# A change to a kernel

A Trainium2 kernel in raw Bass. Each change is traced through the code before it is run; then its result is given, and at the end why.

## The inputs

From the reference program:

~~~python
kernel_name = 'mk_decoder_postln_d4_seqx_r8_5be4a2'
~~~

The reference program's inputs, by name, type and shape:

~~~text
x: float32 [4, 256, 128]
ctx_1024: float32 [4, 512, 128]
mask_BxS2_bf1: bool [4, 512]
L0_attn_mask: int32 [1, 1, 256, 256]
L0_attn_w_kvc: float32 [128, 128]
L0_attn_b_kvc: float32 [128]
L0_attn_w_kvu: float32 [128, 256]
L0_attn_b_kvu: float32 [256]
L0_attn_w_qc: float32 [128, 32]
L0_attn_b_qc: float32 [32]
L0_attn_w_qu: float32 [32, 128]
L0_attn_b_qu: float32 [128]
L0_attn_w_o: float32 [128, 128]
L0_attn_b_o: float32 [128]
L0_xattn_g_x: float32 [128]
L0_xattn_b_x: float32 [128]
L0_xattn_g_l: float32 [128]
L0_xattn_b_l: float32 [128]
L0_xattn_w_q: float32 [128, 512]
L0_xattn_w_kv: float32 [128, 1024]
L0_xattn_w_out: float32 [512, 128]
L0_xattn_g_o: float32 [128]
L0_xattn_b_o: float32 [128]
L0_ffn_Wg: float32 [128, 8]
L0_ffn_bg: float32 [8]
L0_ffn_We: float32 [8, 128, 128]
L0_ffn_be: float32 [8, 128]
L1_attn_Wq: float32 [128, 128]
L1_attn_Wk: float32 [128, 128]
L1_attn_Wv: float32 [128, 128]
L1_attn_Wo: float32 [128, 128]
L1_attn_lambda_q1: float32 [4]
L1_attn_lambda_k1: float32 [4]
L1_attn_lambda_q2: float32 [4]
L1_attn_lambda_k2: float32 [4]
L1_attn_subln_g: float32 [8]
L1_xattn_Wq_w: float32 [128, 128]
L1_xattn_Wq_b: float32 [128]
L1_xattn_Wk_w: float32 [128, 128]
L1_xattn_Wk_b: float32 [128]
L1_xattn_Wv_w: float32 [128, 128]
L1_xattn_Wv_b: float32 [128]
L1_ffn_Wqkv: float32 [6, 128, 3072]
L1_ffn_q_scale: float32 [6, 64]
L1_ffn_k_scale: float32 [6, 64]
L1_ffn_Wo: float32 [6, 1024, 128]
L1_ffn_ln_g: float32 [6, 128]
L1_ffn_ln_b: float32 [6, 128]
L1_ffn_W1: float32 [6, 128, 682]
L1_ffn_b1: float32 [6, 682]
L1_ffn_W2: float32 [6, 341, 128]
L1_ffn_b2: float32 [6, 128]
L2_attn_Wq: float32 [128, 128]
L2_attn_bq: float32 [128]
L2_attn_Wk: float32 [128, 128]
L2_attn_bk: float32 [128]
L2_attn_Wv: float32 [128, 128]
L2_attn_bv: float32 [128]
L2_attn_Wp: float32 [8, 8]
L2_xattn_w_cq: float32 [128]
L2_xattn_b_cq: float32 []
L2_xattn_w_c: float32 [128]
L2_xattn_b_c: float32 []
L2_xattn_w_q: float32 [128]
L2_xattn_b_q: float32 []
L2_xattn_W_l: float32 [128, 512]
L2_xattn_b_l: float32 [128]
L2_ffn_Wg: float32 [128, 8]
L2_ffn_bg: float32 [8]
L2_ffn_W1: float32 [8, 128, 512]
L2_ffn_b1: float32 [8, 512]
L2_ffn_W2: float32 [8, 512, 128]
L2_ffn_b2: float32 [8, 128]
L3_attn_Wq: float32 [128, 128]
L3_attn_bq: float32 [128]
L3_attn_Wk: float32 [128, 128]
L3_attn_bk: float32 [128]
L3_attn_Wv: float32 [128, 128]
L3_attn_bv: float32 [128]
L3_attn_Wp: float32 [128, 128]
L3_attn_bp: float32 [128]
L3_xattn_Wv: float32 [128, 128]
L3_xattn_Wk: float32 [128, 128]
L3_xattn_Wq: float32 [128, 128]
L3_xattn_Wo: float32 [128, 128]
L3_xattn_bo: float32 [128]
L3_ffn_ln_g: float32 [128]
L3_ffn_ln_b: float32 [128]
L3_ffn_Wr: float32 [128, 7]
L3_ffn_W1: float32 [7, 128, 512]
L3_ffn_W3: float32 [7, 128, 512]
L3_ffn_W2: float32 [7, 512, 128]
L3_ffn_W1s: float32 [128, 512]
L3_ffn_W3s: float32 [128, 512]
L3_ffn_W2s: float32 [512, 128]
~~~

## The kernel

This version passes the check below. Parts that the changes do not touch are left out, as marked.

~~~python
from contextlib import ExitStack
import numpy as np
import concourse.bass as bass
from concourse import mybir
F32 = mybir.dt.float32
BF16 = mybir.dt.bfloat16
I32 = mybir.dt.int32
U32 = mybir.dt.uint32
U8 = mybir.dt.uint8
ALU = mybir.AluOpType
ACT = mybir.ActivationFunctionType
AX = mybir.AxisListType
P = 128
D = 128
B = 4
S = 256
# ... lines 17 to 21 left out
STRIP = 32
# ... lines 23 to 31 left out
    def done(self, name, turn=0):
        return self.sem, turn * len(self.names) + self.place[name]
# ... lines 34 to 38 left out
    of = chip.lasting.get(name)
# ... lines 40 to 55 left out
def tail_dve(nc, eng, chip, t, dve, pool, turn, addend, residual, seq=None, of=""):
# ... lines 57 to 72 left out
def tail_pool(nc, eng, chip, t, dve, pool, turn, of=""):
# ... lines 74 to 100 left out
PAIR = 2
STRIPS = 4
class Count:
# ... lines 104 to 106 left out
        self.before, self.by = self.value, by
# ... lines 108 to 111 left out
    def landed(self):
        self.value += 16
        return self.sem, 16
    def of(self, k):
        return self.sem, self.before + self.by * (k + 1)
class Named:
    def __init__(self, count, names):
        self.count, self.names, self.turn = count, list(names), 0
        self.place = {n: k for k, n in enumerate(self.names)}
        assert len(self.place) == len(self.names)
    def end(self, name):
        assert self.names[self.turn] == name, (self.names[self.turn], name)
        self.turn += 1
        return self.count.one()
    def done(self, name):
        return self.count.of(self.place[name])
def counted(chip, name, by=1):
    if name not in chip.counts:
        chip.counts[name] = Count(chip.stay.enter_context(chip.nc.semaphore(name)))
    return chip.counts[name].begin(by)
def stepped(chip, name, names):
    return Named(counted(chip, name), names)
LAG = 4
MISC = 7
class Strips:
    def __init__(self, nc, chip, ctx, label, NH, NK, turn_at=None):
        sb = lambda n, s, dt=F32: ctx.enter_context(nc.sbuf_tensor(f"{label}_{n}", s, dt))
        count = lambda n, by=1: counted(chip, f"heads_{n}", by)
        self.NH, self.NK, self.KT, self.hd = NH, NK, NK // P, D // NH
        self.G, self.J = NH // STRIPS, NK // S
        self.GP, self.U = self.G // 2, 2 * self.J
        self.last = self.U - 1
        assert self.U == self.KT
        G, J = self.G, self.J
        self.q, self.k = sb("q", [P, G, B, S]), sb("k", [P, G, B, NK])
        self.v = sb("v", [P, B, self.KT, 16, STRIP])
        self.nm = sb("nm", [P, B, self.GP, QT, 2 * STRIPS])
        self.shift = sb("shift", [2 * STRIPS, 2, S])
# ... lines 150 to 156 stand in the diff
        self.scoredT, self.exped = count("scoredT"), count("exped")
        self.summed, self.copied = count("summed"), count("copied")
        self.headed, self.inverted, self.attended = count("headed"), count("inverted"), count("attended")
        self.crossed, self.uncrossed = count("crossed"), count("uncrossed")
        self.projected = count("projected")
        self.turn_at = turn_at
        self.close_at = G + 5 if turn_at is None else turn_at + 1
        self.slots = (B - 1) * G + self.close_at + 3
        self.misc = {}
        for b in range(B):
            for m in range(self.GP):
                self.misc[b * G + 2 * m + 2, self.last] = ("shift", b, m)
                self.misc[b * G + 2 * m + 7, 0] = ("heads", b, m)
            if turn_at is not None:
                self.misc[b * G + turn_at, 0] = ("turn", b, 0)
                self.misc[b * G + turn_at + 1, self.last] = ("out", b, 0)
        assert len(self.misc) == B * (2 * self.GP + (0 if turn_at is None else 2))
        self.order = [self.misc[at] for at in sorted(self.misc)]
    def pair(self, b, g, u):
        return (b * self.G + g) * self.U + u
    def bank(self, b, g, u, i):
        return (2 * self.pair(b, g, u) + i) % 3
    def quad(self, u):
        return u // 2, STRIPS // 2 * (u % 2), STRIPS // 2 * (1 - u % 2)
    def group(self, t):
        return t // self.G, t % self.G
    def here(self, t):
# ... lines 184 to 208 stand in the diff
        sp.wait_ge(*h.shifted.of(n))
        if n:
            sp.wait_ge(*h.shift_in.of(n - 1))
        sp.dma_start(h.q[h.hd:P:STRIP, 2 * m:2 * m + 2, b, :], h.shift[:, n % 2, :]).then_inc(*h.shift_in.landed())
        if between is not None:
            between(n)
    sp.wait_ge(*h.shift_in.of(B * h.GP - 1))
def strips_pad(nc, eng, h):
    nc.gpsimd.memset(h.q[:, :, 0:PAIR, :], 0.0).then_inc(*h.padded_q.one())
    nc.gpsimd.memset(h.v[:, :, :, :, 9:STRIP], 0.0)
    nc.gpsimd.memset(h.v[:, :, :, :, 8:9], 1.0).then_inc(*h.v_padded.one())
    nc.gpsimd.memset(h.q[:, :, PAIR:B, :], 0.0).then_inc(*h.padded_q.one())
def strips_pad_keys(nc, chip, h, i):
    n = PAIR * h.NK // 512
    for x in range(n):
        keys = h.k[:, :, PAIR * i:PAIR * i + PAIR, :].rearrange("p g b n -> p g (b n)")[:, :, 512 * x:512 * (x + 1)]
        last = nc.scalar.activation(keys, fp(chip.ones).unsqueeze(1).to_broadcast([P, h.G, 512]), ACT.Copy)
    last.then_inc(*h.padded_k.one())
def strips_pe(nc, eng, chip, h, vhead, v_ready, mask=None, early=None, late=None, ahead={}):
    ps = chip.ps
    n_of = lambda b, g, u, i: 2 * h.pair(b, g, u) + i
# ... lines 230 to 237 stand in the diff
        b, g = h.group(t)
        n = 2 * h.pair(b, g, u) + i
        if i == 0 and u == 0 and g % 2 == 0:
            eng.wait_ge(*h.shift_in.of(b * h.GP + g // 2))
        if n >= 3:
            eng.wait_ge(*h.exped.of(n - 3))
    def masks(slot, u):
        if h.here(slot):
            for i in range(2):
                scores_free(slot, u, i)
                nc.tensor.matmul(ps[:, h.bank(*h.group(slot), u, i), :], chip.ident_b[:, :],
                                 mask[0].rearrange("p t k -> p (t k)"), start=True, stop=False)
        if h.here(slot - LAG):
            for i in range(2):
                scoresT_free(slot - LAG, u, i)
                nc.tensor.matmul(ps[:, 3 + h.bank(*h.group(slot - LAG), u, i), :], chip.ident_b[:, :], mask[1].rearrange("p t k -> p (t k)"), start=True, stop=False)
    def scores(t, u, i, p):
        (b, g), (j, _, s0) = h.group(t), h.quad(u)
        s, bank = s0 + i, h.bank(b, g, u, i)
        if p == 0 and mask is None:
            scores_free(t, u, i)
        qt, key = (p, 0) if h.J == 1 else (j, p * S)
        strip = slice(STRIP * s, STRIP * s + STRIP)
        out = nc.tensor.matmul(ps[:, bank, p * S:(p + 1) * S], h.q[strip, g, b, qt * P:(qt + 1) * P], h.k[strip, g, b, key:key + S],
                               start=mask is None, stop=mask is None or p == 1, tile_position=(STRIP * s, 0))
        if p == 1:
            out.then_inc(*h.scored.one())
    def scoresT(t, u, i, p):
# ... lines 266 to 274 left out
        strip = slice(STRIP * s, STRIP * s + STRIP)
        out = nc.tensor.matmul(ps[:, 3 + h.bank(b, g, u, i), p * S:(p + 1) * S], h.k[strip, g, b, kt * P:(kt + 1) * P], h.q[strip, g, b, :],
                               start=mask is None, stop=mask is None or p == 1, tile_position=(STRIP * s, 0))
        if p == 1:
            out.then_inc(*h.scoredT.one())
    def values(t, kt):
# ... lines 281 to 287 left out
        for s in range(STRIPS):
            at = STRIP * s
            last = nc.tensor.matmul(ps[at:at + STRIP, 6, 0:S], h.v[:, b, kt, vhead(STRIPS * g + s), :],
# ... lines 291 to 294 left out
    def shift(b, m):
        eng.wait_ge(*h.maxed.of(2 * h.pair(b, 2 * m + 1, h.last) + 1))
        for qt in range(QT):
            last = nc.tensor.transpose(ps[0:2 * STRIPS, MISC, qt * P:(qt + 1) * P], h.nm[:, b, m, qt, :], chip.ident[:, :])
# ... lines 299 to 336 left out
def strips_act(nc, eng, chip, h, attT=None):
# ... lines 338 to 360 left out
def strips_dve(nc, eng, chip, h, c, heads_of, addend, late=None):
# ... lines 362 to 373 left out
    def shift(b, m):
# ... lines 375 to 378 left out
        nc.vector.tensor_copy(h.shift[:, n % 2, :], ps[0:2 * STRIPS, MISC, 0:S]).then_inc(*h.shifted.one())
    def heads(b, m):
        eng.wait_ge(*h.headed.of(b * h.GP + m))
        o = ps[:, MISC, :].rearrange("p (t h c) -> p t h c", t=QT, c=STRIP)
# ... lines 383 to 425 left out
class Closing:
    def __init__(self, nc, chip, ctx, label, h):
        self.t = Tail(nc, ctx, label)
        count = lambda n: counted(chip, f"closing_{n}")
        h.added, self.stats, self.var = count("added"), count("stats"), count("var")
        self.raised, self.rstd, self.normed = count("raised"), count("rstd"), count("normed")
# ... lines 432 to 518 left out
        def _(eng):
            nc.vector.tensor_copy(fp(chip.ident_b), fp(chip.ident))
            for u, unit in enumerate(units):
                eng.wait_ge(*pe.done(f"turn{u}"))
                for i, (dst, src) in enumerate(unit):
                    last = nc.vector.tensor_copy(dst, chip.ps[:, u % 8, i * P:i * P + src.shape[0]])
                last.then_inc(*dve.end(f"copy{u}"))
def l0_attn(nc, chip):
    with ExitStack() as ctx:
        sb = lambda n, s, dt=F32: ctx.enter_context(nc.sbuf_tensor(f"l0a_{n}", s, dt))
        h = Strips(nc, chip, ctx, "l0a", 16, S, turn_at=16 // STRIPS + 6)
        c = Closing(nc, chip, ctx, "l0a", h)
        mq, mf, mk = sb("mq", [P, QT, S], BF16), sb("mf", [P, QT, S]), sb("mk", [P, QT, S], BF16)
        N = PAIR * S
        xT, latent, low = sb("xT", [P, B // PAIR, N]), sb("latent", [P, B // PAIR, N]), sb("low", [32, B // PAIR, N])
        q1, k1 = sb("q1", [P, B // PAIR, N]), sb("k1", [P, B // PAIR, N])
        att, attT = sb("att", [P, 2, QT, 16, 8]), sb("attT", [P, 2, S])
        wq, wk = sb("wq", [32, D]), sb("wk", [P, D])
        rows = sb("rows", [1, 2, D])
        cols, low_col, bv = sb("cols", [P, 3]), sb("low_col", [32, 1]), sb("bv", [P, 16, 8])
        ps, w = chip.ps, chip.w
        pe = stepped(chip, "first_pe", ["xT0", "cols", "maskT", "latent0", "low0", "q0", "k0", "v0", "xT1", "latent1", "low1", "q1", "k1", "v1"])
        pool = stepped(chip, "first_pool", ["rows", "wq", "wk"])
        act = stepped(chip, "first_act", ["latent0", "q0", "xT1", "latent1", "low1", "q1", "k1"])
        dve = stepped(chip, "first_dve", ["mask", "maskb", "xT0", "cols", "scaled", "bv", "maskT", "low0", "k0", "v0", "v1"])
        scale = float(1 / np.sqrt(np.float32(h.hd)))
        heads_of = lambda b: att[:, b % 2, :, :, :]
        bq, bk, bl = cols[:, 0:1], cols[:, 1:2], cols[:, 2:3]
# ... lines 547 to 553 stand in the diff
                    sp.dma_start(dst, src).then_inc(chip.later_loaded, 16)
            strips_shift(sp, h, between)
            sp.wait_ge(chip.later_loaded, 16 * len(chip.later_loads))
        @block.gpsimd
        def _(eng):
            h.by_strip(nc, rows[:, 0, :], w["L0_attn_b_qu"])
            h.by_strip(nc, rows[:, 1, :], w["L0_attn_b_kvu"][:, 0:D]).then_inc(*pool.end("rows"))
            h.by_strip(nc, fp(wq), w["L0_attn_w_qu"]).then_inc(*pool.end("wq"))
            h.by_strip(nc, fp(wk), w["L0_attn_w_kvu"][:, 0:D]).then_inc(*pool.end("wk"))
            strips_pad(nc, eng, h)
            for b in range(B):
                closing_pool(nc, eng, chip, c, b)
        @block.scalar
        def _(eng):
            strips_pad_keys(nc, chip, h, 0)
            eng.wait_ge(*pe.done("latent0"))
            eng.wait_ge(*dve.done("scaled"))
# ... lines 571 to 577 stand in the diff
            nc.scalar.activation(latent[:, 1, :], ps[:, 5, :], ACT.Identity, bias=bl).then_inc(*act.end("latent1"))
            eng.wait_ge(*pe.done("low1"))
            nc.scalar.activation(low[:, 1, :], ps[0:32, 6, :], ACT.Identity, bias=fp(low_col)).then_inc(*act.end("low1"))
            eng.wait_ge(*pe.done("q1"))
            nc.scalar.activation(q1[:, 1, :], ps[:, 4, :], ACT.Identity, bias=bq, scale=scale).then_inc(*act.end("q1"))
# ... lines 583 to 589 stand in the diff
            nc.vector.tensor_scalar(fp(mf), w["L0_attn_mask"], 0, MASKED, ALU.is_equal, ALU.mult).then_inc(*dve.end("mask"))
            eng.wait_ge(*dve.done("mask"))
            nc.vector.tensor_copy(fp(mq), fp(mf)).then_inc(*dve.end("maskb"))
            eng.wait_ge(*pe.done("xT0"))
            nc.vector.tensor_copy(xT[:, 0, :], ps[:, 4, :]).then_inc(*dve.end("xT0"))
            eng.wait_ge(*pe.done("cols"))
            nc.vector.tensor_scalar(cols[:, 0:1], ps[:, 6, 0:1], scale, None, ALU.mult)
            nc.vector.tensor_copy(cols[:, 1:3], ps[:, 6, 1:3]).then_inc(*dve.end("cols"))
            nc.vector.tensor_copy(fp(low_col), ps[0:32, 6, 3:4]).then_inc(*dve.end("scaled"))
            nc.vector.tensor_copy(fp(bv).rearrange("p h c -> p (h c)"), ps[:, 7, 0:D]).then_inc(*dve.end("bv"))
            eng.wait_ge(*pe.done("maskT"))
            nc.vector.tensor_copy(fp(mk), ps[:, 2:4, 0:S]).then_inc(*dve.end("maskT"))
            eng.wait_ge(*pe.done("low0"))
            eng.wait_ge(*dve.done("scaled"))
            nc.vector.tensor_scalar(low[:, 0, :], ps[0:32, 6, :], low_col[:, 0:1], None, ALU.add).then_inc(*dve.end("low0"))
            eng.wait_ge(*pe.done("k0"))
            nc.vector.tensor_scalar(k1[:, 0, :], ps[:, 1, :], bk, None, ALU.add).then_inc(*dve.end("k0"))
            def v(i, bank):
                eng.wait_ge(*pe.done(f"v{i}"))
                if i == 0:
                    eng.wait_ge(*dve.done("bv"))
                    eng.wait_ge(*h.v_padded.of(0))
                nc.vector.tensor_tensor(h.v[:, PAIR * i:PAIR * i + PAIR, :, :, 0:8].rearrange("p b t h c -> p (b t) h c"),
                                        ps[:, bank, :].rearrange("p (x h c) -> p x h c", h=16, c=8),
                                        fp(bv).unsqueeze(1).to_broadcast([P, PAIR * QT, 16, 8]), ALU.add).then_inc(*dve.end(f"v{i}"))
            def late(slot, u):
                if (slot, u) == (2, 0):
# ... lines 617 to 620 left out
        def _(eng):
# ... lines 622 to 659 left out
            def early(slot, u):
# ... lines 661 to 668 left out
                    v(1, 6)
                if (slot, u) == (LAG - 1, 1):
                    eng.wait_ge(*act.done("k1"))
                    eng.wait_ge(*dve.done("v1"))
            def late(kind, b):
                if kind == "turn":
                    strips_turn(nc, eng, chip, h, b, heads_of(b).rearrange("p t h c -> p t (h c)"))
                else:
                    strips_out(nc, eng, chip, h, b, attT, w["L0_attn_w_o"], w["L0_attn_b_o"])
            strips_pe(nc, eng, chip, h, lambda i: i, lambda i: dve.done(f"v{i}"), mask=(mq, mk), early=early, late=late)
            stay_busy(nc, chip, 0, 8)
def l3_xattn(nc, chip):
    with ExitStack() as ctx:
        sb = lambda n, s, dt=F32: ctx.enter_context(nc.sbuf_tensor(f"l3x_{n}", s, dt))
        h = Strips(nc, chip, ctx, "l3x", 16, S2, turn_at=16 // STRIPS + 6)
        c = Closing(nc, chip, ctx, "l3x", h)
        xT = sb("xT", [P, B // PAIR, PAIR * S])
        q1, k1 = sb("q1", [P, B // PAIR, PAIR * S]), sb("k1", [P, B // PAIR, PAIR * S2])
        wq, wk = sb("wq", [P, D]), sb("wk", [P, D])
        att, attT = sb("att", [P, 2, QT, 16, 8]), sb("attT", [P, 2, S])
        ps, w = chip.ps, chip.w
        pe = stepped(chip, "first_pe", ["xT0", "k0", "k1", "q0", "v0", "v1", "xT1", "q1", "k2", "k3", "v2", "v3"])
        pool = stepped(chip, "first_pool", ["wk"])
        act = stepped(chip, "first_act", ["k0", "q0", "xT1", "q1", "k2", "k3"])
        dve = stepped(chip, "first_dve", ["xT0", "k1", "v0", "v1", "v2", "v3"])
        scale = float(np.float32(1) / np.sqrt(np.float32(D)))
        heads_of = lambda b: att[:, b % 2, :, :, :]
# ... lines 696 to 702 stand in the diff
            h.by_strip(nc, fp(wk), w["L3_xattn_Wk"][:, 0, :])
            h.by_strip(nc, fp(wq), w["L3_xattn_Wq"][:, 0, :]).then_inc(*pool.end("wk"))
            strips_pad(nc, eng, h)
            for b in range(B):
                closing_pool(nc, eng, chip, c, b)
        @block.scalar
        def _(eng):
            strips_pad_keys(nc, chip, h, 0)
            eng.wait_ge(*pe.done("k0"))
# ... lines 712 to 718 stand in the diff
            nc.scalar.activation(q1[:, 1, :], ps[:, 5, :], ACT.Copy, scale=scale).then_inc(*act.end("q1"))
            for b, bank in ((2, 6), (3, 4)):
# ... lines 721 to 727 stand in the diff
            eng.wait_ge(*pe.done("xT0"))
            nc.vector.tensor_copy(xT[:, 0, :], ps[:, 4, :]).then_inc(*dve.end("xT0"))
            eng.wait_ge(*pe.done("k1"))
            nc.vector.tensor_copy(k1[:, 0, S2:2 * S2], ps[:, 6, :]).then_inc(*dve.end("k1"))
            def v(b, bank):
                eng.wait_ge(*pe.done(f"v{b}"))
                if b == 0:
                    eng.wait_ge(*h.v_padded.of(0))
                nc.vector.tensor_copy(h.v[:, b, :, :, 0:8], ps[:, bank, :].rearrange("p (x h c) -> p x h c", h=16, c=8)).then_inc(*dve.end(f"v{b}"))
            def late(slot, u):
                if (slot, u) == (2, 0):
                    v(2, 5)
                if (slot, u) == (2, 1):
                    v(3, 6)
            v(0, 2)
            v(1, 3)
            strips_dve(nc, eng, chip, h, c, heads_of, lambda b: ps[:, MISC, 0:S].rearrange("p (t d) -> p t d", t=QT), late)
        @block.tensor
        def _(eng):
            def k(b, bank):
                nc.tensor.matmul(ps[:, bank, :], fp(wk), chip.ctxT[:, b, :], start=True, stop=True).then_inc(*pe.end(f"k{b}"))
            def v(b, bank):
                for x in range(CT):
                    last = nc.tensor.matmul(ps[:, bank, x * P:(x + 1) * P], chip.ctxT[:, b, x * P:(x + 1) * P], w["L3_xattn_Wv"][:, 0, :],
                                            start=True, stop=True)
                last.then_inc(*pe.end(f"v{b}"))
            turn_tokens(nc, chip, 4, 0).then_inc(*pe.end("xT0"))
# ... lines 755 to 758 left out
            nc.tensor.matmul(ps[:, 7, :], fp(wq), xT[:, 0, :], start=True, stop=True).then_inc(*pe.end("q0"))
# ... lines 760 to 763 left out
            eng.wait_ge(*act.done("q0"))
            eng.wait_ge(*dve.done("v1"))
            def early(slot, u):
                if (slot, u) == (0, 0):
                    eng.wait_ge(*act.done("xT1"))
                    nc.tensor.matmul(ps[:, 5, :], fp(wq), xT[:, 1, :], start=True, stop=True).then_inc(*pe.end("q1"))
# ... lines 770 to 776 left out
                    eng.wait_ge(*act.done("k2"))
                    v(3, 6)
                if (slot, u) == (LAG - 1, h.last):
                    eng.wait_ge(*act.done("k3"))
                    eng.wait_ge(*dve.done("v3"))
            def late(kind, b):
                if kind == "turn":
                    strips_turn(nc, eng, chip, h, b, heads_of(b).rearrange("p t h c -> p t (h c)"))
                else:
                    strips_out(nc, eng, chip, h, b, attT, w["L3_xattn_Wo"][:, 0, :], w["L3_xattn_bo"])
            strips_pe(nc, eng, chip, h, lambda i: i, lambda i: dve.done(f"v{PAIR * i + 1}"), early=early, late=late)
            stay_busy(nc, chip, 0, 6)
def l2_attn(nc, chip):
    with ExitStack() as ctx:
        sb = lambda n, s, dt=F32: ctx.enter_context(nc.sbuf_tensor(f"l2a_{n}", s, dt))
        h = Strips(nc, chip, ctx, "l2a", 16, S)
        c = Closing(nc, chip, ctx, "l2a", h)
        pairs, N = range(B // PAIR), PAIR * S
        block_diag, bv = sb("block_diag", [P, STRIPS, h.hd, h.G]), sb("bv", [P, 16, 8])
        xT = sb("xT", [P, B // PAIR, N])
        q0, k0, q1, k1 = [sb(n, [P, B // PAIR, N]) for n in ("q0", "k0", "q1", "k1")]
        att = sb("att", [P, 2, QT, 16, 8])
        ps, w = chip.ps, chip.w
        pe = stepped(chip, "first_pe", ["xT0", "q0_0", "k0_0", "bv", "q1_0", "k1_0", "v0", "xT1", "q0_1", "k0_1", "q1_1", "k1_1", "v1"])
        act = stepped(chip, "first_act", ["q0_0", "q1_0", "xT1", "q0_1", "k0_1", "q1_1", "k1_1"])
        dve = stepped(chip, "first_dve", ["block_diag", "xT0", "k0_0", "bv", "k1_0", "v0", "v1"])
        scale = float(1 / np.sqrt(h.hd))
        heads_of = lambda b: att[:, b % 2, :, :, :]
# ... lines 805 to 811 stand in the diff
            strips_pad(nc, eng, h)
            for b in range(B):
                closing_pool(nc, eng, chip, c, b)
        @block.scalar
        def _(eng):
            strips_pad_keys(nc, chip, h, 0)
            eng.wait_ge(*pe.done("q0_0"))
# ... lines 819 to 825 stand in the diff
            nc.scalar.activation(q0[:, 1, :], ps[:, 5, :], ACT.Identity, bias=w["L2_attn_bq"]).then_inc(*act.end("q0_1"))
            eng.wait_ge(*pe.done("k0_1"))
            nc.scalar.activation(k0[:, 1, :], ps[:, 6, :], ACT.Identity, bias=w["L2_attn_bk"]).then_inc(*act.end("k0_1"))
            eng.wait_ge(*pe.done("q1_1"))
            nc.scalar.activation(q1[:, 1, :], ps[:, 4, :], ACT.Copy, scale=scale).then_inc(*act.end("q1_1"))
# ... lines 831 to 837 stand in the diff
            nc.vector.tensor_tensor(fp(block_diag).rearrange("p s d g -> p g s d"),
                                    w["L2_attn_Wp"].unsqueeze(1).unsqueeze(1).to_broadcast([P, h.G, STRIPS, h.hd]),
                                    w["c_heads"].rearrange("p (g s) -> p g s", s=STRIPS).unsqueeze(3).to_broadcast([P, h.G, STRIPS, h.hd]),
                                    ALU.mult).then_inc(*dve.end("block_diag"))
            eng.wait_ge(*pe.done("xT0"))
            nc.vector.tensor_copy(xT[:, 0, :], ps[:, 4, :]).then_inc(*dve.end("xT0"))
            eng.wait_ge(*pe.done("k0_0"))
            nc.vector.tensor_scalar(k0[:, 0, :], ps[:, 6, :], w["L2_attn_bk"], None, ALU.add).then_inc(*dve.end("k0_0"))
            eng.wait_ge(*pe.done("bv"))
            nc.vector.tensor_copy(fp(bv).rearrange("p h c -> p (h c)"), ps[:, 7, 0:D]).then_inc(*dve.end("bv"))
            eng.wait_ge(*pe.done("k1_0"))
            nc.vector.tensor_copy(k1[:, 0, :], ps[:, 1, :]).then_inc(*dve.end("k1_0"))
            def v(i, bank):
                eng.wait_ge(*pe.done(f"v{i}"))
                if i == 0:
                    eng.wait_ge(*dve.done("bv"))
                    eng.wait_ge(*h.v_padded.of(0))
                nc.vector.tensor_tensor(h.v[:, PAIR * i:PAIR * i + PAIR, :, :, 0:8].rearrange("p b t h c -> p (b t) h c"),
                                        ps[:, bank, :].rearrange("p (x h c) -> p x h c", h=16, c=8),
                                        fp(bv).unsqueeze(1).to_broadcast([P, PAIR * QT, 16, 8]), ALU.add).then_inc(*dve.end(f"v{i}"))
            def late(slot, u):
                if (slot, u) == (2, 0):
                    v(1, 6)
            v(0, 2)
            strips_dve(nc, eng, chip, h, c, heads_of, lambda b: heads_of(b).rearrange("p t h c -> p t (h c)"), late)
        @block.tensor
        def _(eng):
# ... lines 865 to 875 left out
            nc.tensor.matmul(ps[:, 0, :], mixed, q0[:, 0, :], start=True, stop=True).then_inc(*pe.end("q1_0"))
            eng.wait_ge(*dve.done("k0_0"))
            nc.tensor.matmul(ps[:, 1, :], mixed, k0[:, 0, :], start=True, stop=True).then_inc(*pe.end("k1_0"))
# ... lines 879 to 882 left out
            def early(slot, u):
# ... lines 884 to 887 left out
                if (slot, u) == (1, 0):
                    eng.wait_ge(*act.done("q0_1"))
                    nc.tensor.matmul(ps[:, 4, :], mixed, q0[:, 1, :], start=True, stop=True).then_inc(*pe.end("q1_1"))
                    eng.wait_ge(*act.done("k0_1"))
                    nc.tensor.matmul(ps[:, 5, :], mixed, k0[:, 1, :], start=True, stop=True).then_inc(*pe.end("k1_1"))
                if (slot, u) == (1, 1):
                    v(1, 6)
                if (slot, u) == (LAG - 1, 1):
                    eng.wait_ge(*act.done("k1_1"))
# ... lines 897 to 900 left out
def l1_attn(nc, chip):
    with ExitStack() as ctx:
        sb = lambda n, s, dt=F32: ctx.enter_context(nc.sbuf_tensor(f"l1a_{n}", s, dt))
        G = 32 // STRIPS
        h = Strips(nc, chip, ctx, "l1a", 32, S, turn_at=G + 8)
        c = Closing(nc, chip, ctx, "l1a", h)
        N = PAIR * S
        xT = sb("xT", [P, B // PAIR, N])
        q1, k1 = sb("q1", [P, B // PAIR, N]), sb("k1", [P, B // PAIR, N])
        cosine, sine = sb("cosine", [P, 2, N]), sb("sine", [P, 2, N])
        weights = sb("weights", [P, 2, 2, D])
        lam, lam2, neglam = sb("lam", [P, 2, 4]), sb("lam2", [P, 2]), sb("neglam", [P, 1])
        gain = sb("gain", [P, 8])
        diff, sq = sb("diff", [P, QT, 16, 8]), sb("sq", [P, QT, 16, 8])
        ms, rms = sb("ms", [P, QT, 16]), sb("rms", [P, QT, 16])
        att, attT = sb("att", [P, 2, QT, 32, 8]), sb("attT", [P, 2, S])
        gained = sb("gained", [P, QT, 16, 8])
        ps, w = chip.ps, chip.w
        projections = [f"{k}{i}" for i in range(B // PAIR) for k in ("xT", "q", "qswap", "k", "kswap", "v")]
        pe = stepped(chip, "first_pe", projections)
        act = stepped(chip, "first_act", ["lam", "xT1"])
        dve = stepped(chip, "first_dve", ["products", "sums", "neglam", "xT0"] +
                      [f"{k}{i}" for i in range(B // PAIR) for k in ("qcos", "qsin", "q", "kcos", "ksin", "k", "v")])
        pool = stepped(chip, "first_pool", ["q", "k"])
        count = lambda n: counted(chip, f"differential_{n}")
        diffs, squares, means, raised, roots, scaled, gains = [count(n) for n in ("diff", "sq", "ms", "raised", "roots", "scaled", "gained")]
        heads_of = lambda b: att[:, b % 2, :, :, :]
# ... lines 928 to 934 stand in the diff
            for m, k in enumerate("qk"):
                h.by_strip(nc, weights[:, m, 0, :], w[f"L1_attn_W{k}"])
                to = weights[:, m, 1, :].rearrange("k (s i two g) -> k two g s i", s=STRIPS, i=2, two=2)
                of = w[f"L1_attn_W{k}"].rearrange("k (g s i two) -> k two g s i", s=STRIPS, i=2, two=2)
                for n in range(2):
                    last = nc.gpsimd.tensor_copy(to[:, n], of[:, 1 - n])
                last.then_inc(*pool.end(k))
            strips_pad(nc, eng, h)
            for b in range(B):
                eng.wait_ge(*means.of(b))
                nc.gpsimd.tensor_tensor(fp(rms), fp(ms), chip.eps[:, 0:1].unsqueeze(2).to_broadcast([P, QT, 16]), ALU.add).then_inc(*raised.one())
                eng.wait_ge(*raised.of(b))
                nc.gpsimd.tensor_tensor(fp(rms), fp(rms), chip.neghalf[:, 0:32].rearrange("p (t h) -> p t h", t=QT), ALU.pow).then_inc(*roots.one())
                closing_pool(nc, eng, chip, c, b)
        @block.scalar
        def _(eng):
            strips_pad_keys(nc, chip, h, 0)
            eng.wait_ge(*dve.done("sums"))
# ... lines 953 to 961 stand in the diff
            nc.vector.tensor_tensor(lam[:, 0, :], w["L1_attn_lambda_q1"], w["L1_attn_lambda_k1"], ALU.mult)
            nc.vector.tensor_tensor(lam[:, 1, :], w["L1_attn_lambda_q2"], w["L1_attn_lambda_k2"], ALU.mult).then_inc(*dve.end("products"))
            nc.vector.tensor_scalar(fp(gain), w["L1_attn_subln_g"], 1.0 - LAMBDA_INIT, None, ALU.mult)
            eng.wait_ge(*dve.done("products"))
            nc.vector.tensor_reduce(fp(lam2), fp(lam), AX.X, ALU.add).then_inc(*dve.end("sums"))
            eng.wait_ge(*act.done("lam"))
            nc.vector.scalar_tensor_tensor(fp(neglam), lam2[:, 1:2], -LAMBDA_INIT, lam2[:, 0:1], ALU.add, ALU.subtract).then_inc(*dve.end("neglam"))
            eng.wait_ge(*pe.done("xT0"))
            nc.vector.tensor_copy(xT[:, 0, :], ps[:, 4, :]).then_inc(*dve.end("xT0"))
            def rotate(i, m, banks):
                k, table = "qk"[m], lambda n: w["c_rope"][:, m, n, :].unsqueeze(1).to_broadcast([P, PAIR, S])
                by_batch = lambda t: t.rearrange("p (b n) -> p b n", b=PAIR)
                if (i, m) != (0, 0):
                    eng.wait_ge(*dve.done("qk"[1 - m] + str(i - 1 + m)))
                eng.wait_ge(*pe.done(f"{k}{i}"))
                nc.vector.tensor_tensor(by_batch(cosine[:, m, :]), by_batch(ps[:, banks[0], :]), table(0), ALU.mult).then_inc(*dve.end(f"{k}cos{i}"))
                eng.wait_ge(*pe.done(f"{k}swap{i}"))
                nc.vector.tensor_tensor(by_batch(sine[:, m, :]), by_batch(ps[:, banks[1], :]), table(1), ALU.mult).then_inc(*dve.end(f"{k}sin{i}"))
                eng.wait_ge(*dve.done(f"{k}sin{i}"))
                nc.vector.tensor_tensor((q1, k1)[m][:, i, :], cosine[:, m, :], sine[:, m, :], ALU.add).then_inc(*dve.end(f"{k}{i}"))
            def v(i, bank):
                eng.wait_ge(*pe.done(f"v{i}"))
                if i == 0:
                    eng.wait_ge(*h.v_padded.of(0))
                nc.vector.tensor_copy(h.v[:, PAIR * i:PAIR * i + PAIR, :, :, 0:8].rearrange("p b t h c -> p (b t) h c"),
                                      ps[:, bank, :].rearrange("p (x h c) -> p x h c", h=16, c=8)).then_inc(*dve.end(f"v{i}"))
            def late(slot, u):
# ... lines 989 to 1091 left out
def l3_attn(nc, chip):
    with ExitStack() as ctx:
        sb = lambda n, s: ctx.enter_context(nc.sbuf_tensor(f"l3a_{n}", s, F32))
        PAIRS, TILES = B // PAIR, PAIR * QT
        N = PAIR * S
# ... lines 1097 to 1103 left out
        pe = Steps(pe_s, ["xT0", "xT1", "k0", "q0", "v0", "k1", "q1", "v1", "kv0", "oT0", "kv1", "y0", "oT1", "y1"])
        dve = Steps(dve_s, ["xT0", "lowk0", "lowq0", "k0", "q0", "v0", "lowk1", "kv0", "lowq1", "k1", "q1", "v1", "kv1", "sum0", "stats0", "var0",
                            "sum1", "stats1", "var1", "normed0", "normed1"])
        act = Steps(act_s, ["xT1", "k0", "q0", "k1", "q1", "oT0", "oT1"])
        pool = Steps(pool_s, ["rest"] + both("vareps", "rstd"))
        Q, K = 0, 1
        bank = {"q0": 0, "q1": 1, "k0": 2, "k1": 3, "v0": 4, "v1": 5, "kv0": 6, "kv1": 7, "oT0": 0, "oT1": 1, "y0": 2, "y1": 3}
# ... lines 1111 to 1280 left out
def l0_ffn(nc, chip):
    E, TILES, AHEAD = 8, B * QT, 3
    with ExitStack() as ctx:
# ... lines 1284 to 1292 left out
        each = lambda n, count=TILES: [f"{n}{i}" for i in range(count)]
# ... lines 1294 to 1437 left out
def l1_xattn(nc, chip):
    with ExitStack() as ctx:
# ... lines 1440 to 1447 left out
        pe = Steps(pe_s, ["k0", "v0", "xT0", "xT1", "q0", "q1", "k1", "v1", "s0", "k2", "v2", "s1", "k3", "v3", "t0", "t1", "s2", "o0", "s3",
                          "o1", "t2", "t3", "o2", "o3"])
        closed = lambda b: [f"{s}{b}" for s in ("o", "stats", "var")]
        dve = Steps(dve_s, ["xT0", "q0", "q1", "nm0", "k2", "nm1", "k3", "rden0", "c0", "rden1", "c1", "nm2"] + closed(0) +
                    ["nm3", "normed0"] + closed(1) + ["rden2", "c2", "normed1", "rden3", "c3"] + closed(2) + ["normed2"] + closed(3) + ["normed3"])
        act = Steps(act_s, ["k0", "v0", "xT1", "k1", "v1", "exp0", "v2", "exp1", "c0", "v3", "c1", "exp2", "exp3", "c2", "c3"])
# ... lines 1454 to 1935 left out
def l0_xattn(nc, chip):
    H, DH, NK = 8, 64, S2 + S
    KT, PAIRS = NK // P, H // 2
    ITEMS, N = PAIRS * QT, B * PAIRS * QT
    with ExitStack() as ctx:
# ... lines 1941 to 1944 left out
        kvT = sb("kvT", [P, NK])
        qT, kT, v = sb("qT", [P, 2, PAIRS, S]), sb("kT", [P, 2, PAIRS, NK]), sb("v", [P, 2, KT, H * DH])
        p, pT = sb("p", [P, 2, 2, NK]), sb("pT", [P, 2, 2 * KT, P])
# ... lines 1948 to 1956 left out
        KINDS = ["q0", "q1", "k0", "k1", "l0", "k2", "k3", "l1"]
# ... lines 1958 to 1970 left out
        INPUTS = [["z0", "z1"], ["q0", "q1"], ["y", "k0"], ["k1", "l0"], ["k2", "k3"], ["l1", "v0"], ["v1", "v2"], ["v3", "v4", "v5"]]
# ... lines 1972 to 2015 left out
        def _(eng):
# ... lines 2017 to 2034 left out
            def kept(name, b):
# ... lines 2036 to 2040 left out
                elif name == "z1":
                    last = nc.vector.tensor_scalar(kvT[:, S2:NK], bank[:, 0:S], w["L0_xattn_g_l"], w["L0_xattn_b_l"], ALU.mult, ALU.add)
                else:
# ... lines 2044 to 2048 left out
                    else:
                        last = nc.vector.tensor_copy(kT[:, half, 2 * g:2 * g + 2, S2:NK], bank.rearrange("p (c t) -> p c t", c=2))
# ... lines 2051 to 2146 left out
        def _(eng):
# ... lines 2148 to 2150 left out
            def weights(n):
# ... lines 2152 to 2154 left out
                for j in range(2):
                    last = nc.scalar.activation(p[:, n % 2, j, :], flat(n)[:, j * NK:(j + 1) * NK], ACT.Exp, bias=top[:, n % 2, j:j + 1],
                                                accum_out=den[:, n % 2, j:j + 1])
                last.then_inc(*exp_s.end(f"X{n}"))
            def turned(n):
# ... lines 2160 to 2162 left out
                for j in range(2):
                    last = nc.scalar.activation(pT[:, n % 2, j * KT:(j + 1) * KT, :].rearrange("p i q -> p (i q)"), flat(n)[:, j * NK:(j + 1) * NK], ACT.Copy)
# ... lines 2165 to 2180 left out
        def _(eng):
            def inputs(name, b):
# ... lines 2183 to 2190 left out
                elif name == "k0" and b >= 2:
# ... lines 2192 to 2198 left out
                if name == "q0":
# ... lines 2200 to 2204 left out
                elif name[0] in "ql":
                    g, wt = int(name[1]), wq if name[0] == "q" else wkv
                    for i, c in enumerate((2 * g, 2 * g + 1)):
                        last = nc.tensor.matmul(bank[:, i * S:(i + 1) * S], wt[:, c * P:(c + 1) * P], kvT[:, S2:NK], start=True, stop=True)
# ... lines 2209 to 2215 left out
            def scores(n):
# ... lines 2217 to 2227 left out
                def product(j, dst, lo, hi):
                    rows = slice(DH * j, DH * j + DH)
                    return nc.tensor.matmul(dst, qT[rows, half, c, q * P:(q + 1) * P], kT[rows, half, c, lo:hi],
                                            start=(hi == NK), stop=True, tile_position=(DH * j, 0))
                product(0, ps[:, at, :], 0, S2)
                product(1, ps[:, at + 1, S:2 * S], S2, NK).then_inc(*pe_l.end(f"L{n}"))
                product(1, ps[:, at + 2, :], 0, S2)
                eng.wait_ge(*pe_l.done(f"L{n}"))
                product(0, ps[:, at + 1, 0:S], S2, NK).then_inc(*pe_s.end(f"S{n}"))
# ... lines 2237 to 2297 left out
def l2_ffn(nc, chip):
    E, F, T, TILES, N, RING = 8, 512, B * S, B * QT, L2_TILES, 6
    C = F // P
    ROW = 2 * F + C
    with ExitStack() as ctx:
# ... lines 2303 to 2308 left out
        offs, at = sb("offs", [P, TILES + 1, E]), sb("at", [P, TILES, E])
# ... lines 2310 to 2340 left out
        def _(sp):
            sp.dma_start(xs.rearrange("(i p) d -> p i d", p=P), chip.zeros[:, :].unsqueeze(1).to_broadcast([P, N, D])).then_inc(*emptied.landed())
            sp.wait_ge(*scattered.of(TILES - 1))
            for g, group in enumerate(L2_GROUPS):
                sp.dma_start(xg[:, group.start:group.stop, :], xs[group.start * P:group.stop * P, :].rearrange("(i p) d -> p i d", p=P))\
                    .then_inc(*rows_in[g].landed())
            for g, group in enumerate(L2_GROUPS):
                sp.wait_ge(*ydve.done(f"y{g}"))
                sp.dma_start(ys[group.start * P:group.stop * P, :].rearrange("(i p) d -> p i d", p=P), yg[:, group.start:group.stop, :])\
                    .then_inc(*stored.landed())
        @block.gpsimd
        def _(eng):
            def scatter(q):
                nc.gpsimd.indirect_dma_start(xs, bass.IndirectOffsetOnAxis(ap=sent[:, q:q + 1], axis=0), chip.x_tok[:, q // QT, q % QT, :], None)\
                    .then_inc(*scattered.landed())
            def weights(j):
                if j >= RING:
                    eng.wait_ge(*mpe.done(f"y{j - RING}"))
                nc.gpsimd.indirect_dma_start(wr[:, j % RING, :], None, chip.a["L2_ffn_rows"], bass.IndirectOffsetOnAxis(ap=wanted[:, j:j + 1], axis=0))\
                    .then_inc(*weights_in[j % RING].landed())
# ... lines 2361 to 2371 left out
            for q in range(TILES):
                nc.gpsimd.indirect_dma_start(back[:, q, :], None, ys, bass.IndirectOffsetOnAxis(ap=sent[:, q:q + 1], axis=0))\
                    .then_inc(*gathered[q // QT].landed())
# ... lines 2375 to 2538 left out
def l3_ffn(nc, chip):
    E, F, T, TILES = 7, 512, B * S, B * QT
    C, K, N = F // P, L3_SLOTS // P, L3_SLOTS
    with ExitStack() as ctx:
# ... lines 2543 to 2593 left out
        def _(sp):
            sp.dma_start(xs.rearrange("(i p) d -> p i d", p=P), chip.zeros[:, :].unsqueeze(1).to_broadcast([P, E * K, D]))\
                .then_inc(*emptied.landed())
            for r in range(E + 1):
                one_of = lambda m: a[f"L3_ffn_{m}"][r - 1, :, :] if r else a[f"L3_ffn_{m}s"]
                sp.dma_start(w1[:, r, :], one_of("W1")).then_inc(*loaded[r].landed())
                sp.dma_start(w3[:, r, :], one_of("W3")).then_inc(*loaded[r].landed())
                sp.dma_start(w2[:, r, :, :], one_of("W2").rearrange("(c p) d -> p c d", p=P)).then_inc(*loaded[r].landed())
            sp.wait_ge(*scattered.of(2 * TILES - 1))
            for r in range(1, E + 1):
                sp.dma_start(xg[:, r - 1, :, :], xs[(r - 1) * N:r * N, :].rearrange("(i p) d -> p i d", p=P)).then_inc(*loaded[r].landed())
            for r in range(1, E + 1):
                sp.wait_ge(*yact.done(f"y{r}"))
                sp.dma_start(ys[(r - 1) * N:r * N, :].rearrange("(i p) d -> p i d", p=P),
                             yg[:, r - 1, :].rearrange("p (i d) -> p i d", d=D)).then_inc(*stored.landed())
# ... lines 2609 to 2615 left out
        def _(eng):
# ... lines 2617 to 2622 left out
            for i in range(2 * TILES):
                if i % TILES == 0:
                    eng.wait_ge(*cdve.done(f"sent{i // TILES}"))
                nc.gpsimd.indirect_dma_start(xs, bass.IndirectOffsetOnAxis(ap=sent[:, i:i + 1], axis=0), z[:, i % TILES, :], None,
                                                bounds_check=E * N - 1, oob_is_err=False)\
                    .then_inc(*scattered.landed())
            eng.wait_ge(*stored.of(E - 1))
            for q in range(TILES):
                for i in (q, TILES + q):
                    nc.gpsimd.indirect_dma_start(back[:, i, :], None, ys, bass.IndirectOffsetOnAxis(ap=home[:, i:i + 1], axis=0))\
                        .then_inc(*gathered[q // QT].landed())
# ... lines 2634 to 2995 left out
ACT_PLAN = """X0 e4' c7' q0 e5'    tab xn' c0 X1 q1 gelu0' gelu1' gelu2'    X2 c1 e6' q2    X3 c2 e7' q3 v8
# ... lines 2997 to 3001 left out
def l1_ffn_layers(nc, chip, f):
    H, DH, L = FFN_HEADS, FFN_DH, FFN_LAYERS
# ... lines 3004 to 3026 left out
        w.S, w.T, w.V = lasting(chip, "scores", each("S", ITEMS)), lasting(chip, "turned", each("T", ITEMS)), lasting(chip, "values", each("V", ITEMS))
# ... lines 3028 to 3101 left out
def l1_ffn_run(eng, plan, lead, step):
    def body(u):
        for name in plan:
            kind = name.rstrip("0123456789'")
            unit = u.past(name.count("'") - lead.get(kind, 0))
# ... lines 3107 to 3130 left out
def l1_ffn_dve(nc, eng, chip, f, w):
    DH = FFN_DH
# ... lines 3133 to 3304 left out
        before = {0: "v8", 2: "v9", 3: "v10", 4: "v11"}
# ... lines 3306 to 3357 left out
        before = x if c >= BEHIND else x.past(1)
# ... lines 3359 to 3367 left out
        of = ([(0, w.p[:, c % 2, :, :, :])] if x.real else []) + ([(1, w.att[:, c % 2, :, :, :])] if before.real else [])
# ... lines 3369 to 3398 left out
        at, n = FFN_CHUNKS[i]
        of = FFN_IN if part == "gate" else 0
# ... lines 3401 to 3424 left out
        for i, (at, n) in enumerate(FFN_CHUNKS):
# ... lines 3426 to 3431 left out
def constants():
# ... lines 3433 to 3438 left out
    by_strip = np.arange(D).reshape(8, STRIPS, 4).transpose(1, 2, 0).reshape(D)
# ... lines 3440 to 3447 left out
    before = (np.arange(P)[:, None] < np.arange(P)[None, :]).astype(f)
# ... lines 3449 to 3477 left out
        for of, stack in ((2, ctx), (1, layer_1), (0, layer_0)):
# ... lines 3479 to 3550 left out
~~~

## The check

Each version is built for the chip and then run in the instruction-level simulator with its race detector on. The run must end, and the outputs must be finite and agree with the reference within bounds. A version can fail by a data race, a semaphore race, a deadlock, NaN or inf, wrong values, a read of memory that it has not written, or a refusal by the build. The simulator fills memory that was never written with NaN and refuses most reads of bytes that still belong to an earlier tile.

## Change 1, to the kernel above

~~~diff
--- before.py
+++ after.py
@@ -150,7 +150,7 @@
         self.e = sb("e", [P, 2, STRIPS, J, 512])
         self.oT = sb("oT", [P, 2, G, S])
         self.rec = sb("rec", [P, QT, 8])
-        self.heads_in = [count(f"heads_in{b}", 16 * 2 * STRIPS) for b in range(B)]
+        self.heads_in = [count(f"heads_in{b}", 16 * 2 * STRIPS) for b in range(B // PAIR)]
         self.padded_q, self.padded_k, self.v_padded = count("padded_q"), count("padded_k"), count("v_padded")
         self.scored, self.maxed = count("scored"), count("maxed")
         self.turned, self.shifted, self.shift_in = count("turned"), count("shifted"), count("shift_in", 16)
@@ -184,25 +184,18 @@
         return 0 <= t < B * self.G
     def by_strip(self, nc, dst, src):
         return nc.gpsimd.tensor_copy(dst.rearrange("k (s d g) -> k g s d", s=STRIPS, d=self.hd), src.rearrange("k (g s d) -> k g s d", s=STRIPS, d=self.hd))
-def strips_load_queries(eng, h, i, n, q1):
-    b = PAIR * i + n
-    for at in range(0, P, STRIP):
-        eng.dma_start(h.q[at:at + h.hd, :, b, :], q1[at:at + STRIP, i, n * S:(n + 1) * S]).then_inc(*h.heads_in[b].landed())
-def strips_load_begin(eng, h, q1, q_ready):
-    eng.wait_ge(*h.padded_q.of(0))
-    eng.wait_ge(*q_ready)
-    strips_load_queries(eng, h, 0, 0, q1)
-def strips_load(eng, h, i, q1, k1, q_ready, k_ready):
+def strips_load_queries(eng, h, i, q1, q_ready):
     eng.wait_ge(*h.padded_q.of(i))
     eng.wait_ge(*q_ready)
+    for at in range(0, P, STRIP):
+        eng.dma_start(h.q[at:at + h.hd, :, PAIR * i:PAIR * i + PAIR, :], q1[at:at + STRIP, i, :].rearrange("p (b n) -> p b n", b=PAIR))\
+            .then_inc(*h.heads_in[i].landed())
+def strips_load_keys(eng, h, i, k1, k_ready):
     eng.wait_ge(*h.padded_k.of(i))
     eng.wait_ge(*k_ready)
-    for n in range(PAIR):
-        b = PAIR * i + n
-        if b:
-            strips_load_queries(eng, h, i, n, q1)
-        for at in range(0, P, STRIP):
-            eng.dma_start(h.k[at:at + h.hd, :, b, :], k1[at:at + STRIP, i, n * h.NK:(n + 1) * h.NK]).then_inc(*h.heads_in[b].landed())
+    for at in range(0, P, STRIP):
+        eng.dma_start(h.k[at:at + h.hd, :, PAIR * i:PAIR * i + PAIR, :], k1[at:at + STRIP, i, :].rearrange("p (b n) -> p b n", b=PAIR))\
+            .then_inc(*h.heads_in[i].landed())
 def strips_shift(sp, h, between=None):
     for n in range(B * h.GP):
         b, m = n // h.GP, n % h.GP
@@ -230,8 +223,8 @@
     def scores_free(t, u, i):
         b, g = h.group(t)
         n = 2 * h.pair(b, g, u) + i
-        if i == 0 and u == 0 and g == 0:
-            eng.wait_ge(*h.heads_in[b].of(0))
+        if i == 0 and u == 0 and g == 0 and b % PAIR == 0:
+            eng.wait_ge(*h.heads_in[b // PAIR].of(0))
         if n >= 3:
             eng.wait_ge(*h.maxed.of(n - 3))
     def scoresT_free(t, u, i):
@@ -547,7 +540,7 @@
         block = ctx.enter_context(nc.Block())
         @block.sync
         def _(sp):
-            strips_load(sp, h, 0, q1, k1, act.done("q0"), dve.done("k0"))
+            strips_load_keys(sp, h, 0, k1, dve.done("k0"))
             def between(n):
                 step = -(-len(chip.later_loads) // (B * h.GP))
                 for dst, src in chip.later_loads[n * step:(n + 1) * step]:
@@ -571,7 +564,7 @@
             nc.scalar.activation(latent[:, 0, :], ps[:, 5, :], ACT.Identity, bias=bl).then_inc(*act.end("latent0"))
             eng.wait_ge(*pe.done("q0"))
             nc.scalar.activation(q1[:, 0, :], ps[:, 0, :], ACT.Identity, bias=bq, scale=scale).then_inc(*act.end("q0"))
-            strips_load_begin(eng, h, q1, act.done("q0"))
+            strips_load_queries(eng, h, 0, q1, act.done("q0"))
             eng.wait_ge(*pe.done("xT1"))
             nc.scalar.activation(xT[:, 1, :], ps[:, 4, :], ACT.Copy).then_inc(*act.end("xT1"))
             eng.wait_ge(*pe.done("latent1"))
@@ -583,7 +576,8 @@
             eng.wait_ge(*pe.done("k1"))
             nc.scalar.activation(k1[:, 1, :], ps[:, 5, :], ACT.Identity, bias=bk).then_inc(*act.end("k1"))
             strips_pad_keys(nc, chip, h, 1)
-            strips_load(eng, h, 1, q1, k1, act.done("q1"), act.done("k1"))
+            strips_load_queries(eng, h, 1, q1, act.done("q1"))
+            strips_load_keys(eng, h, 1, k1, act.done("k1"))
             strips_act(nc, eng, chip, h, attT)
         @block.vector
         def _(eng):
@@ -696,7 +690,7 @@
         block = ctx.enter_context(nc.Block())
         @block.sync
         def _(sp):
-            strips_load(sp, h, 0, q1, k1, act.done("q0"), dve.done("k1"))
+            strips_load_keys(sp, h, 0, k1, dve.done("k1"))
             strips_shift(sp, h)
         @block.gpsimd
         def _(eng):
@@ -712,7 +706,7 @@
             nc.scalar.activation(k1[:, 0, 0:S2], ps[:, 5, :], ACT.Copy).then_inc(*act.end("k0"))
             eng.wait_ge(*pe.done("q0"))
             nc.scalar.activation(q1[:, 0, :], ps[:, 7, :], ACT.Copy, scale=scale).then_inc(*act.end("q0"))
-            strips_load_begin(eng, h, q1, act.done("q0"))
+            strips_load_queries(eng, h, 0, q1, act.done("q0"))
             eng.wait_ge(*pe.done("xT1"))
             nc.scalar.activation(xT[:, 1, :], ps[:, 4, :], ACT.Copy).then_inc(*act.end("xT1"))
             eng.wait_ge(*pe.done("q1"))
@@ -721,7 +715,8 @@
                 eng.wait_ge(*pe.done(f"k{b}"))
                 nc.scalar.activation(k1[:, 1, (b - 2) * S2:(b - 1) * S2], ps[:, bank, :], ACT.Copy).then_inc(*act.end(f"k{b}"))
             strips_pad_keys(nc, chip, h, 1)
-            strips_load(eng, h, 1, q1, k1, act.done("q1"), act.done("k3"))
+            strips_load_queries(eng, h, 1, q1, act.done("q1"))
+            strips_load_keys(eng, h, 1, k1, act.done("k3"))
             strips_act(nc, eng, chip, h, attT)
         @block.vector
         def _(eng):
@@ -805,7 +800,7 @@
         block = ctx.enter_context(nc.Block())
         @block.sync
         def _(sp):
-            strips_load(sp, h, 0, q1, k1, act.done("q1_0"), dve.done("k1_0"))
+            strips_load_keys(sp, h, 0, k1, dve.done("k1_0"))
             strips_shift(sp, h)
         @block.gpsimd
         def _(eng):
@@ -819,7 +814,7 @@
             nc.scalar.activation(q0[:, 0, :], ps[:, 5, :], ACT.Identity, bias=w["L2_attn_bq"]).then_inc(*act.end("q0_0"))
             eng.wait_ge(*pe.done("q1_0"))
             nc.scalar.activation(q1[:, 0, :], ps[:, 0, :], ACT.Copy, scale=scale).then_inc(*act.end("q1_0"))
-            strips_load_begin(eng, h, q1, act.done("q1_0"))
+            strips_load_queries(eng, h, 0, q1, act.done("q1_0"))
             eng.wait_ge(*pe.done("xT1"))
             nc.scalar.activation(xT[:, 1, :], ps[:, 4, :], ACT.Copy).then_inc(*act.end("xT1"))
             eng.wait_ge(*pe.done("q0_1"))
@@ -831,7 +826,8 @@
             eng.wait_ge(*pe.done("k1_1"))
             nc.scalar.activation(k1[:, 1, :], ps[:, 5, :], ACT.Copy).then_inc(*act.end("k1_1"))
             strips_pad_keys(nc, chip, h, 1)
-            strips_load(eng, h, 1, q1, k1, act.done("q1_1"), act.done("k1_1"))
+            strips_load_queries(eng, h, 1, q1, act.done("q1_1"))
+            strips_load_keys(eng, h, 1, k1, act.done("k1_1"))
             strips_act(nc, eng, chip, h)
         @block.vector
         def _(eng):
@@ -928,7 +924,7 @@
         block = ctx.enter_context(nc.Block())
         @block.sync
         def _(sp):
-            strips_load(sp, h, 0, q1, k1, dve.done("q0"), dve.done("k0"))
+            strips_load_keys(sp, h, 0, k1, dve.done("k0"))
             strips_shift(sp, h)
         @block.gpsimd
         def _(eng):
@@ -953,9 +949,10 @@
             nc.scalar.activation(fp(lam2), fp(lam2), ACT.Exp).then_inc(*act.end("lam"))
             eng.wait_ge(*pe.done("xT1"))
             nc.scalar.activation(xT[:, 1, :], ps[:, 4, :], ACT.Copy).then_inc(*act.end("xT1"))
-            strips_load_begin(eng, h, q1, dve.done("q0"))
+            strips_load_queries(eng, h, 0, q1, dve.done("q0"))
             strips_pad_keys(nc, chip, h, 1)
-            strips_load(eng, h, 1, q1, k1, dve.done("q1"), dve.done("k1"))
+            strips_load_queries(eng, h, 1, q1, dve.done("q1"))
+            strips_load_keys(eng, h, 1, k1, dve.done("k1"))
             strips_act(nc, eng, chip, h, attT)
         @block.vector
         def _(eng):
~~~

### Trace

1. The diff, hunk by hunk.
- `heads_in`: `range(B)` becomes `range(B // PAIR)`, so 4 semaphores become 2, still with `by` = 16*2*STRIPS = 128.
- Loaders: `strips_load_queries` and `strips_load_keys` each move a pair of batches per DMA. The buffers are `h.q`, `h.k`, `q1` and `k1`.
- `scores_free`: waits on `heads_in[b // PAIR]`, only at even `b`.
- l0_attn: SP loads keys of pair 0, ACT loads queries of pair 0, and ACT loads both for pair 1.
- l3_xattn: the same, with SP waiting on `dve.done("k1")`.
- l2_attn: the same, with SP waiting on `dve.done("k1_0")`.
- l1_attn: the same, with SP waiting on `dve.done("k0")`.

2. Count of `heads_in`. For pair 0, `for at in range(0, P, STRIP)` makes 4 trips (0, 32, 64, 96) in the query loader and 4 in the key loader. That is 8 DMAs, each `landed()` adding 16, so 128 in all. `of(0)` returns before + 128. The wait needs the whole total, so no subset of the DMAs can meet it, although ACT and SP both add to it. Pair 1 gives 128 on its own semaphore. Every strip layer issues the same number. The count closes.

3. Shapes. In l0, l2 and l3x, NH = 16, hd = 8 and G = 4. The query destination is [8, 4, 2, 256] and the source is [32, 2, 256]: 16384 elements each. The source partition within a strip is d*4 + g, and the destination runs d, g, b, n, so the orders match. In l1, hd = 4 and G = 8, again 32 rows. For l3x keys, n = 512 and the source row holds 1024 elements; the destination takes batches 0:2, which are adjacent. Columns b and n are contiguous on both sides, so each side can fold to a 512- or 1024-element run, leaving three dims at the destination. The partitions of `h.q` and `h.k` come from dim 0. The Trainium skill supports this form: only dim 0 steps partitions on an SBUF side. Last pair: `PAIR * i:PAIR * i + PAIR` = 2:4, inside B = 4.

4. Does padding still precede the query load? The memset of `h.q[:, :, 0:PAIR, :]` gives `padded_q.of(0)`, and that of `PAIR:B` gives `of(1)`. The query loader waits on `padded_q.of(i)`, which covers both batches of the pair. The key loader waits on `padded_k.of(i)`, and the pad at `i` covers `PAIR * i:PAIR * i + PAIR`. Both close.

5. SP no longer waits on `padded_q`; can `strips_shift` on SP overwrite before the pad lands? It waits on `h.shifted.of(n)`. That follows the shift transpose on PE, which waits on `maxed`, which follows `scores`. The scores of batch 0 waited on all 128 of `heads_in[0]`, the queries among them, and those waited on `padded_q.of(0)`. Batch 2 goes through `heads_in[1]` the same way. The order is transitive and closes.

6. PE side. For slot t = 0, `scores_free` waits on `heads_in[0]`. For b = 1 there is no wait, but PE's stream has passed that wait and it covered both batches. b = 2 waits on `heads_in[1]`; b = 3 follows it. `scoresT` comes LAG slots later. No gap.

7. Waits lost by the SP key loads. The old call passed both `q_ready` and `k_ready`; the new one keeps only `k_ready`. Who writes every byte of `k1[:, 0, :]` in each layer?
- l0: `tensor_scalar(k1[:, 0, :], ps[:, 1, :], ...)` on DVE ends "k0", the whole row. SP waits on `dve.done("k0")`. Covered.
- l2: `tensor_copy(k1[:, 0, :], ps[:, 1, :])` ends "k1_0", the whole row. Covered.
- l1: `(q1, k1)[m][:, i, :]` ends "k0" on DVE, the whole row. Covered.
- l3x: two writers. ACT writes `nc.scalar.activation(k1[:, 0, 0:S2], ps[:, 5, :], ACT.Copy).then_inc(*act.end("k0"))`. DVE writes `k1[:, 0, S2:2 * S2]` and ends "k1".

8. In l3x, SP now runs `strips_load_keys(sp, h, 0, k1, dve.done("k1"))`, and its DMAs read `k1[at:at + STRIP, 0, :]`, all 1024 columns. Before, the wait on `act.done("q0")` stood there too. The act list is ["k0", "q0", ...], so that value also implied ACT's "k0". It is gone. Does anything else order ACT's write before the SP read?
- `padded_k.of(0)`: incremented by `strips_pad_keys(nc, chip, h, 0)`, which ACT issues before the wait on `pe.done("k0")` and before the copy. It says nothing about the later copy.
- `dve.done("k1")`: DVE waited on `pe.done("xT0")` and `pe.done("k1")`, neither of which is an ACT event by name. On PE, "k1" follows "k0" in the list, so the bank-5 product is done, but not ACT's copy out of it.
- Lines 755 to 758, between "xT0" and "q0" on PE, are left out. "k0" goes to bank 5 (ACT reads `ps[:, 5, :]`) and "k1" to bank 6, so bank reuse calls for no wait on ACT between them. No printed line gives such a wait.

So the DMA and the ACT write of columns 0:512 have no printed order. The pad, the DVE copy and the ACT copy can end at nearly the same time, and the DMA can read stale columns.

9. Does ACT's own query load close this? `strips_load_queries(eng, h, 0, q1, act.done("q0"))` runs on ACT and reads only `q1`. It holds back the ACT queue, not SP. PE's wait on `heads_in[0]` waits for the DMAs to land, not for their sources to be written in time. Open.

10. Remaining loads. l3x pair 1 on ACT waits on `act.done("k3")`; both k2 and k3 are ACT copies, in that order in the list, so both halves are covered. l0 pair 1 waits on "q1" and "k1" of ACT; l2 on "q1_1" and "k1_1"; l1 on DVE "q1" and "k1", each from whole-row writes. ACT queue order is the same as before apart from batch 1's queries of pair 0 moving from SP to ACT, and the waits there are on events PE and DVE reach without `heads_in`. No cycle is seen.

11. Weighing. One fault is found: in l3_xattn the SP DMA reads `k1[:, 0, 0:S2]`, which ACT writes with no ordering wait. The race detector should meet it as two unordered accesses to SBUF. Wrong values or a read of unwritten bytes would be consequences of the same gap, less certain because they depend on timing. The only escape would be a wait on ACT in the unseen PE lines. The forecast is a data race.

Verdict before the run: it fails with a data race (chance of passing: 6 in 100).

### Result

The version failed with a data race.

~~~text
RaceCondition: Single-core race (core 0)
READ(l3x_k1) without proper synchronization with prior op WRITE(l3x_k1) which is Activation instruction #2293, but this READ is only synchronized with Activation instructions through #2292. The current op is SDMA packets on HWDGE queue of SP (qSPDynamicHW) engines 0,1,2,3,4,5,6,7 (#309 on engine 0).
Prior Instruction I-30407 : ACT Activation wait:S[first_pe]>=41 out=[dt.float32@l3x_k1_set:[[2048, 128], [1, 512]]] in=[dt.float32@ps_set+2560:[[4096, 128], [1, 512]], 0, 1, 0] func=ActivationFunctionType.Copy  update:S[first_act]++1
Current Instruction I-30350 :  SP DMACopy wait:S[first_dve]>=38 out=[dt.float32@l3x_k_set:[[8192, 8], [2048, 4], [1, 1024]]] in=[dt.float32@l3x_k1_set:[[2048, 32], [1, 1], [1, 1024]]] queue=qSPDynamicHW mode=Copy oob_is_err=True cce_op=AluOpType.bypass single_packet=False ant_dge_precooked=False  update:S[heads_heads_in0]+=16
~~~

## Trying a fix

Step 8 found it: `I-30407` is ACT's write of `k1[:, 0, 0:S2]`, its 512 columns; `I-30350` is SP's 1024-column key load, held by `first_dve` >= 38 but ordered only through ACT #2292, one short. SP must wait for `act.done("k0")`; the other key loads have no second writer.

~~~diff
--- before.py
+++ after.py
@@ -691,4 +691,5 @@
         @block.sync
         def _(sp):
+            sp.wait_ge(*act.done("k0"))
             strips_load_keys(sp, h, 0, k1, dve.done("k1"))
             strips_shift(sp, h)
~~~

With the added wait, both halves of `k1[:, 0, :]` are written before SP issues its key DMAs. ACT increments `k0` before `q0`, which the old code waited for, and nothing ACT needs for that copy comes from SP, so no cycle is likely. No count or buffer changes. The remaining risk is a second fault later in `l3_xattn`, behind the race, in the pair loads; the order through `heads_in` makes that unlikely. Chance of passing: 93 in 100.

The patched version passed the check.

The passing run confirms the missing order and that the check finds no second fault behind it; the patched version was not run on a chip. The patch cures the fault. It adds only the order that the read needs and gives up no part of the change. "The other key loads have no second writer" holds of engines, not of writes: in `l3_xattn`, `k1[:, 1, :]` has two writes, both by ACT, and `act.done("k3")` covers them.

## Why change 1 failed

The deciding rule is the message's: a read must be synchronized with every prior write of its bytes. Before the change, `act.done("q0")` protected the key load by its place in the act list, although it was passed as the wait for the queries.

The result on a chip can be wrong: the Trainium skill's overview says engines run in parallel and synchronize only through semaphores, so the DMA may copy stale keys. The failing version was not run on a chip.

The trace in hindsight. The forecast before the run was right. Steps 7 and 8 decided it, by asking who writes each half of the row and which wait covers ACT's half. One remark is false, though the fault does not rest on it: step 10 says that ACT's queue order is otherwise the same, but for pair 1 the old `strips_load` waited for queries and keys and then went batch by batch, while ACT now issues both batches' queries before it waits for the keys. Its clause that the waits there are on events reached without `heads_in` is false too if it is read of pair 1: in `l2_attn` PE issues "q1_1" in slot 1, after the scores of slot 0 have waited for `heads_in[0]`. No cycle follows, since ACT issues the queries of pair 0 before it waits for "q1_1". Step 8 leaned on PE lines that are left out between "xT0" and "q0"; the message settles that doubt, since it shows that no order leads from the write to SP's read. The closing remark of step 10 that no cycle is seen also rested partly on unprinted PE lines; the patched version, which keeps those loaders and runs to the end, settles it for the simulator.

To carry over. When a change drops a wait before a read, list every write of the bytes read and find the wait that still covers it: a wait named for another buffer may have been covering an earlier write by the same engine.
